# A change to a kernel

A Trainium2 kernel in raw Bass. Each change is traced through the code before it is run; then its result is given, and at the end why.

## The kernel

This version passes the check below. Parts that the changes do not touch are left out, as marked.

~~~python
from contextlib import ExitStack
import numpy as np
import concourse.bass as bass
from concourse import mybir
F32 = mybir.dt.float32
F32R = mybir.dt.float32r
I32, U32 = mybir.dt.int32, mybir.dt.uint32
ACT = mybir.ActivationFunctionType
ALU = mybir.AluOpType
AXX = mybir.AxisListType.X
P = 128
B, SEQ, D = 2, 1024, 128
NT = SEQ // P
AT = B * NT
CH = 512
NC = SEQ // CH
H, DH = 16, 64
NPAIR = H // 2
PAIRS = B * NPAIR
# ... lines 20 to 24 left out
BUFFER = [*range(NBUF), 0, 1, 2, *KQ_BUFS, 3, 4, 5, 0, 13, 1]
USE = [BUFFER[:n].count(b) for n, b in enumerate(BUFFER)]
NY = 6
LAST_KQ = max(n for n, b in enumerate(BUFFER) if b in KQ_BUFS)
ROW = M0 * P + M0 + M0 * D + D
O_B1, O_W2, O_B2 = M0 * P, M0 * P + M0, M0 * P + M0 + M0 * D
DI, NS, DTR, DCONV = 256, 16, 8, 4
# ... lines 32 to 37 left out
LO = 64
LN_EPS, NORM_EPS, GATE_EPS = 1e-5, 1e-4, 1e-6
F32_EPS = float(np.finfo(np.float32).eps)
HALF = [slice(0, LO), slice(LO, P)]
NPB = 10
CHUNKS = [("k", 0), ("q", 0), ("k", 1), ("q", 1)]
MAXES = [(t, c) for c in range(NC) for t in range(NT)]
HI_LO = ((0, 0), (0, 1), (1, 0))
LN_ATTN, LN_E0, LN_SSM, LN_E1 = 0, 2, 4, 6
DENSE = [(b, c, m) for b in range(B) for c in range(NC) for m in range(M1)]
LAG = 3
EARLY_UPS = 14
PRE_EW = 11
# ... lines 51 to 56 stand in the diff
FETCH_BEHIND = {6: 1, 7: 3, 8: 5, 9: 7, 10: 9, 11: 11, 12: 13}
SKIP_AT = {1: 14, 2: 11, 3: 11}
class Signal:
    def __init__(self, sem, step=1):
        self.sem, self.step, self.level, self.given = sem, step, {}, 0
    def plan(self, *event):
        self.level[event] = self.step * (len(self.level) + 1)
    def at(self, *event):
        return self.sem, self.level[event]
    def inc(self, *event):
        self.given += self.step
        assert self.level[event] == self.given, (event, self.level[event], self.given)
        return self.sem, self.step
class Chain:
    def __init__(self, sem):
        self.sem, self.n = sem, 0
    def inc(self):
        self.n += 1
        return self.sem, 1
    def now(self):
        return self.sem, self.n
class Banks:
    def __init__(self, banks, held, full, by_act=None, by_dve=None):
        self.banks, self.full, self.by = banks, full, {"act": by_act, "dve": by_dve}
# ... lines 81 to 104 left out
    def empty(self, *event):
        return self.by[self.who[event]].at(*event)
    def inc(self, *event):
        return self.by[self.who[event]].inc(*event)
class Taken:
    def __init__(self, taken):
        self.taken = taken
    def empty(self, *event):
        return self.taken.at(*event)
# ... lines 114 to 120 stand in the diff
         (10, 1, 5): [("logits", 0), ("choose", 0)], (11, 0, 4): [("expo", 0), ("alog",), ("total", 0), ("count", 0, 0)],
         (11, 1, 5): [("count", 0, 1)], (12, 0, 3): [("count", 0, 2)], (12, 1, 3): [("scatter", 0, 0), ("rate", 0)],
         (13, 0, 2): [("scatter", 0, 1)], (13, 0, 5): [("scatter", 0, 2)], (13, 0, 7): [("scatter", 0, 3)],
         (13, 1, 7): [("rows", 0, 0), ("rows", 0, 1)], (14, 0, 2): [("fetch", 0)], (14, 0, 5): [("turn", 0, 0), ("turned", 0, 0)],
         (14, 0, 7): [("fetch", 1), ("rows", 0, 2)], (14, 1, 2): [("fetch", 2)], (14, 1, 5): [("turn", 0, 1), ("turned", 0, 1)],
         (14, 1, 7): [("fetch", 3), ("rows", 0, 3)]}
LAST_EARLY = {0: [("turn", 0, 2), ("turned", 0, 2)] + [("fetch", n) for n in range(4, 8)],
              1: [("turn", 0, 3), ("turned", 0, 3), ("fetch", 8), ("fetch", 9)], 2: [("fetch", 10), ("fetch", 11)], 3: [("fetch", 12)]}
def turned(n):
    return [("lnturn", n, 0), ("lnturn", n, 1), ("lncopy", n, 0), ("lncopy", n, 1)]
def project(pair, chunk):
    return [("proj", pair, *chunk), ("lo", pair, *chunk)]
def largest(*maxes):
    return [step for m in maxes for step in (("max", *m), ("maxed", *m))]
def phase(pair, c):
    last, nxt, ahead = pair - 1, pair + 1, pair + 2
    maxes = [(nxt, *m) for m in MAXES[NT * c:NT * (c + 1)]]
    chunks = [chunk for chunk in CHUNKS[2 * c:2 * c + 2] if ahead < PAIRS and (ahead, *chunk) not in STAGED]
    first, second = ([*map(lambda chunk: project(ahead, chunk), chunks)] + [[], []])[:2]
    pv = [("pv", pair, c, j) for j in range(NT)]
    beside = [EARLY.get((pair, c, j), []) for j in range(NT)]
    order = []
    for j in range(NT):
        order += largest(maxes[j]) + [("score", pair, c, j)]
    if c == NC - 1:
        order.append(("cols", nxt))
    if last >= 0:
        order.append(("out", last, c))
    order += first[:1] + second[:1] + first[1:] + second[1:] + pv[:1] + [("values", nxt, c), ("valued", nxt, c)] + pv[1:2]
    order += beside[1] + ([("sumhalf", pair, 0)] if c == NC - 1 else [("sumhalf", last, NC - 1)] * (last >= 0))
    for j in range(2, NT):
        order += pv[j:j + 1] + beside[j] * (j < NT - 1) + [("row", nxt), ("rowed", nxt)] * (c == NC - 1 and j == 3)
    return order + [("take", pair, c)] + beside[NT - 1]
def bank_of(step):
    kind, pair, *k = step if len(step) > 1 else (*step, 0)
    if kind == "proj" and pair > 1 and (pair, *k) not in STAGED:
        return 2 + CHUNKS.index(tuple(k)) % 2
    return 4 if kind == "values" and pair else FIRST_BANKS.get(step)
def slot_of(step):
# ... lines 160 to 162 left out
    if kind == "score" and pair < LAST:
        return 1 + k[1] % 2
    if kind == "out" and pair < LAST - 1:
# ... lines 166 to 170 left out
def last_phase(f):
    pair, c, js = LAST, f // 2, range(NT // 2 * (f % 2), NT // 2 * (f % 2 + 1))
# ... lines 173 to 176 left out
    pv = [("pv", pair, c, j) for j in js]
# ... lines 178 to 195 left out
    for pair in range(LAST):
# ... lines 197 to 312 left out
    return K.staged.at(pair, what, c) if (pair, what, c) in STAGED else K.work.empty("proj", pair, what, c)
def rows_of(K, n):
    return K.act_rows if n in ACT_ROWS else K.ln_rows
def plan_all(K):
    work, X = K.work, K.X
    K.before_pv, O = {}, Taken(K.taken)
# ... lines 319 to 345 left out
        elif kind in ("sumhalf", "gdir"):
            work.plan("dve", *step, bank=bank_of(step))
        elif kind in ("proj", "row", "values"):
# ... lines 349 to 354 left out
        elif kind in ("lo", "rowed", "valued"):
# ... lines 356 to 376 left out
        elif kind in ("fc1", "xpj") and k[0]:
# ... lines 378 to 380 left out
        elif kind in FILLS:
            work.plan(FILLS[kind], *step, bank=EARLY_BANKS.get(step, 1 if kind == "readd" else None), now=False)
        elif kind in CHUNKED:
# ... lines 384 to 410 left out
def pe_turn_norm(K, pe, n, g):
    b, bank = n % 2, K.work.bank("ln", n, g)
# ... lines 413 to 415 left out
    if K.work.free("ln", n, g):
        pe.wait_ge(*K.work.free("ln", n, g))
    for t in range(4):
        ins = pe.transpose(bank[:, t * P:(t + 1) * P], K.xrows[:, b * NT + 4 * g + t, :], K.ident[:, :])
    ins.then_inc(*K.work.full.inc("ln", n, g))
def pe_score(K, pe, pair, c, j):
    A, slots = K.A, K.slots
    r, q, both, cs, js = pair % 3, pair % 2, slots.bank("score", pair, c, j), slice(c * CH, (c + 1) * CH), slice(j * P, (j + 1) * P)
# ... lines 424 to 427 left out
    wait_slot(K, pe, ("score", pair, c, j))
    for part, (left, right) in enumerate(((A.k_hi[r], A.q_hi[r]), (A.k_hi[r], A.q_lo[r]), (A.k_lo[r], A.q_hi[r]))):
        for s in range(2):
            pe.matmul(both[:, s, :], left[HALF[s], js], right[HALF[s], cs], start=(part == 0), stop=False)
    if c == 0 and j == 0:
        pe.wait_ge(A.guard_set[q], 32 * (pair // 2 + 1))
    for s in range(2):
        ins = pe.matmul(both[:, s, :], A.row_one[HALF[s], :], A.guard[q][HALF[s], cs], start=False, stop=True)
    ins.then_inc(*slots.full.inc("score", pair, c, j))
def pe_max(K, pe, pair, t, c):
    A, work, slots = K.A, K.work, K.slots
    r, both = pair % 3, slots.bank("max", pair, t, c)
    if t % 4 == 0:
        pe.wait_ge(*K.hi.at(pair, "k", c))
        pe.wait_ge(*K.hi.at(pair, "q", t * P // CH))
    wait_slot(K, pe, ("max", pair, t, c))
    for s in range(2):
        ins = pe.matmul(both[:, s, :], A.q_hi[r][HALF[s], t * P:(t + 1) * P], A.k_hi[r][HALF[s], c * CH:(c + 1) * CH],
                        start=True, stop=True)
    ins.then_inc(*slots.full.inc("max", pair, t, c))
def pe_pv(K, pe, pair, c, j):
    A = K.A
# ... lines 450 to 454 left out
    pe.wait_ge(*K.slots.empty("score", pair, c, j))
    for s in range(2):
        ins = pe.matmul(A.O[HALF[s], :], A.V[pair % 2][:, j, s * DH:(s + 1) * DH],
                        A.prob[unit(pair, c, j) % NPB][:, s * CH:(s + 1) * CH], start=(j == 0), stop=(j == NT - 1))
    ins.then_inc(*K.pv_done.inc(pair, c, j))
def pe_proj(K, pe, pair, what, c):
    A, work = K.A, K.work
    b, p = divmod(pair, NPAIR)
    w, bank = A.wk if what == "k" else A.wq, work.bank("proj", pair, what, c)
    if p == 0 and (what, c) == CHUNKS[0]:
        pe.wait_ge(*work.empty("ln", LN_ATTN + b, NT // 4 - 1))
    if pair == 0 and c == 0:
# ... lines 467 to 475 stand in the diff
    b, p = divmod(pair, NPAIR)
    if pair == 0 and h == 0:
        pe.wait_ge(*K.ld["wv"])
    if work.free("values", pair, h):
        pe.wait_ge(*work.free("values", pair, h))
    for t in range(4):
        for s in range(2):
            at = (4 * h + t) * P + s * LO
            ins = pe.matmul(work.bank("values", pair, h)[HALF[s], t * P:(t + 1) * P], K.xnT[:, b, at:at + LO],
                            A.wv[:, 2 * p * DH:(2 * p + 2) * DH], start=True, stop=True)
# ... lines 486 to 490 left out
def pe_sum_half(K, pe, pair, c):
    A, bank = K.A, K.work.bank("sumhalf", pair, c)
    pe.wait_ge(*added(K, pair, c, NT - 1))
    pe.wait_ge(*K.work.free("sumhalf", pair, c))
    for t in range(4):
        for s in range(2):
            for half in range(2):
                at = s * CH + t * P + half * LO
                ins = pe.matmul(bank[HALF[half], s * NT + 4 * c + t:s * NT + 4 * c + t + 1], A.psums[c][:, at:at + LO],
                                A.ones[:, :], start=True, stop=True)
    ins.then_inc(*K.work.full.inc("sumhalf", pair, c))
def pe_out(K, pe, pair, c):
    A, slots = K.A, K.slots
    p, both = pair % NPAIR, slots.bank("out", pair, c)
# ... lines 505 to 508 left out
    for t in range(4):
        for s in range(2):
            ins = pe.matmul(both[:, s, t * P:(t + 1) * P], A.oraw[HALF[s], (4 * c + t) * P:(4 * c + t + 1) * P],
                            A.wo[HALF[s], p * D:(p + 1) * D], start=True, stop=True)
# ... lines 513 to 517 left out
def pe_gate_rows(K, pe, b, c):
    bank = K.work.bank("xr", b, c)
    pe.wait_ge(*K.work.empty("ln", LN_E0 + b, NT // 4 - 1))
# ... lines 521 to 524 left out
    pe.matmul(bank, K.wred[:, :], K.xnT[:, b, c * CH:(c + 1) * CH], start=True, stop=True).then_inc(
        *K.work.full.inc("xr", b, c))
def pe_gate_logits(K, pe, b):
    bank = K.work.bank("logits", b)
# ... lines 529 to 533 left out
        ins = pe.matmul(bank[:, t * E0:(t + 1) * E0], K.xnT[:, b, t * P:(t + 1) * P], K.wgu[:, :], start=True, stop=True)
    ins.then_inc(*K.work.full.inc("logits", b))
def pe_total(K, pe, b):
    R, bank = K.R, K.work.bank("total", b)
# ... lines 538 to 543 left out
        ins = pe.matmul(bank[:, t * E0:TE + E0], R.all1[:, :], R.one[:, 0:TE + E0 - t * E0], start=False, stop=(t == NT))
    ins.then_inc(*K.work.full.inc("total", b))
def pe_turn(K, pe, b, g):
    R, bank, i = K.R, K.work.bank("turn", b, g), b * 4 + g
# ... lines 548 to 552 left out
        ins = pe.transpose(bank[:, t * P:(t + 1) * P], R.slot_rows[i % 2][:, t, :], K.ident[:, :])
    ins.then_inc(*K.work.full.inc("turn", b, g))
def pe_up(K, pe, n):
    R, bank = K.R, K.work.bank("up", n)
# ... lines 557 to 563 left out
        ins = pe.matmul(bank[:, m * P:(m + 1) * P], R.wts[BUFFER[n]][:, m * P:(m + 1) * P], R.slotT[:, j * P:(j + 1) * P],
                        start=True, stop=True)
    ins.then_inc(*K.work.full.inc("up", n))
def pe_down(K, pe, n):
    R, bank = K.R, K.work.bank("down", n)
# ... lines 569 to 572 left out
        ins = pe.matmul(bank[:, 0:D], R.hT[HIDDEN[n]][:, m, :], R.wts[BUFFER[n]][:, O_W2 + m * D:O_W2 + (m + 1) * D],
                        start=(m == 0), stop=(m == M0 - 1))
    ins.then_inc(*K.work.full.inc("down", n))
def pe_fc1(K, pe, b, c=None):
    X, work = K.X, K.work
    for c in range(NC) if c is None else (c,):
        if b:
            pe.wait_ge(*work.empty("ln", LN_SSM + b, c))
        elif c == 0:
            pe.wait_ge(*work.empty("ln", LN_SSM + b, NT // 4 - 1))
# ... lines 583 to 585 left out
        pe.matmul(work.bank("fc1", b, c), X.fc1[:, :], K.xnT[:, b, c * CH:(c + 1) * CH], start=True, stop=True).then_inc(
            *work.full.inc("fc1", b, c))
def pe_inp(K, pe, b, k):
    X, work = K.X, K.work
# ... lines 590 to 596 left out
    work, at = K.work, slice(NT + 4 * c, NT + 4 * c + 4)
# ... lines 598 to 602 left out
    X, work = K.X, K.work
    pe.wait_ge(*work.free("wturn"))
    for k in range(KI):
        ins = pe.transpose(work.bank("wturn")[:, k * P:(k + 1) * P], X.inp[:, k * P:(k + 1) * P], K.ident[:, :])
    ins.then_inc(*work.full.inc("wturn"))
def pe_turn_taps(K, pe, k):
    X, work = K.X, K.work
# ... lines 610 to 612 left out
        at = (k * DCONV + w) * P
        ins = pe.transpose(work.bank("wback", k)[:, w * P:(w + 1) * P], X.tmp[:, at:at + P], K.ident[:, :])
    ins.then_inc(*work.full.inc("wback", k))
def pe_mix(K, pe, k, w, c):
    X, work = K.X, K.work
# ... lines 618 to 621 left out
    ins = pe.matmul(work.bank("mix", k, c), X.taps[:, k * DCONV + w, :], X.h1T[:, w + c * CH:w + (c + 1) * CH], start=(w == 0), stop=(w == DCONV - 1))
    if w == DCONV - 1:
        ins.then_inc(*work.full.inc("mix", k, c))
def pe_xpj(K, pe, b, c=None):
    X, work = K.X, K.work
# ... lines 627 to 640 left out
        ins = pe.matmul(work.bank("xpj", b, c), X.xpj[:, k, :], X.u[b][:, k, c * CH:(c + 1) * CH],
                        start=(k == 0), stop=(k == KI - 1))
    ins.then_inc(*work.full.inc("xpj", b, c))
def pe_dtp(K, pe, b, k):
    X, work = K.X, K.work
# ... lines 646 to 666 left out
        ins = pe.matmul(X.gain[u % 2][:, c * CH:(c + 1) * CH], X.pickr[:, n:n + 1].broadcast_to([P, P]),
                        X.xdr[b][:, c * CH:(c + 1) * CH], start=True, stop=True)
# ... lines 669 to 680 left out
        ins = pe.matmul(X.Y[:, c * CH:(c + 1) * CH], K.ident[:, :], X.hc[u % 3][:, c * CH:(c + 1) * CH],
                        start=(u > 0 and n == 0), stop=(n == NS - 1))
# ... lines 683 to 700 left out
    X, work = K.X, K.work
# ... lines 702 to 710 left out
        ins = pe.matmul(work.bank("outp", b, c), X.outp[:, k, :], X.du[b][:, k, c * CH:(c + 1) * CH],
                        start=(k == 0), stop=(k == KI - 1))
    ins.then_inc(*work.full.inc("outp", b, c))
def pe_fc2(K, pe, b, c):
    X, work = K.X, K.work
# ... lines 716 to 719 left out
        ins = pe.matmul(work.bank("fc2", b, c)[:, t * P:(t + 1) * P], X.tmp[:, (4 * c + t) * P:(4 * c + t + 1) * P],
                        X.fc2[:, :], start=True, stop=True)
    ins.then_inc(*work.full.inc("fc2", b, c))
def pe_gate1(K, pe, b):
    pe.wait_ge(*K.work.empty("ln", LN_E1 + b, NT // 4 - 1))
# ... lines 725 to 728 left out
        ins = pe.matmul(K.work.bank("e1_gate", b)[:, t * E1:(t + 1) * E1], K.xnT[:, b, t * P:(t + 1) * P], K.Y.gw[:, :],
                        start=True, stop=True)
    ins.then_inc(*K.work.full.inc("e1_gate", b))
def pe_up1(K, pe, n):
    Y, work = K.Y, K.work
# ... lines 734 to 743 left out
    for i, (wi, xi) in enumerate(HI_LO):
        ins = pe.matmul(work.bank("up1", n), Y.w1s[wi][:, e, f * P:(f + 1) * P], Y.xs[b][xi][:, c * CH:(c + 1) * CH],
                        start=(i == 0), stop=(i == 2))
    ins.then_inc(*work.full.inc("up1", n))
def pe_down1(K, pe, n):
    Y, work = K.Y, K.work
    b, c, m = DENSE[n]
    bank = work.bank("sum1", b, c)
# ... lines 752 to 758 left out
    for i, (wi, hi) in enumerate(HI_LO):
        ins = pe.matmul(bank, Y.w2s[wi][:, m, :], Y.hr[n % 4][hi][:, :], start=(m == 0 and i == 0), stop=(m == M1 - 1 and i == 2))
# ... lines 761 to 765 left out
    Y, work = K.Y, K.work
# ... lines 767 to 770 left out
        ins = pe.transpose(work.bank("turn1", *LAST_ROWS)[:, t * P:(t + 1) * P], yT[:, t * P:(t + 1) * P], K.ident[:, :])
# ... lines 772 to 775 left out
        ins = pe.transpose(work.bank("up1", LAST_BANK)[:, t * P:(t + 1) * P], yT[:, t * P:(t + 1) * P], K.ident[:, :])
    ins.then_inc(*work.full.inc("turn1", *LAST_ROWS))
def pe_turn1(K, pe, b, c):
    Y, work = K.Y, K.work
# ... lines 780 to 785 left out
        ins = pe.transpose(work.bank("turn1", b, c)[:, t * P:(t + 1) * P], Y.yT[(b * NC + c) % 2][:, t * P:(t + 1) * P],
                           K.ident[:, :])
    ins.then_inc(*work.full.inc("turn1", b, c))
PE_STEPS = {"lnturn": pe_turn_norm, "score": pe_score, "max": pe_max, "pv": pe_pv, "proj": pe_proj, "values": pe_values,
# ... lines 790 to 792 left out
            "down1": pe_down1, "turn1": pe_turn1}
def pe_program(K, pe):
    for kind, *k in K.order:
        if kind in PE_STEPS:
            PE_STEPS[kind](K, pe, *k)
# ... lines 798 to 803 stand in the diff
    bias, hi = (A.bk, A.k_hi) if what == "k" else (A.bq, A.q_hi)
    act.wait_ge(*K.work.full.at("proj", pair, what, c))
    if pair == 0 and c == 0:
        act.wait_ge(*K.ld["b" + what])
    if pair > 2 and (what, c) == CHUNKS[0]:
        act.wait_ge(*K.slots.full.at("score", pair - 3, NC - 1, NT - 1))
    act.activation(hi[pair % 3][:, cs], K.work.bank("proj", pair, what, c), ACT.Identity, bias=bias[:, p:p + 1]).then_inc(
        *K.hi.inc(pair, what, c))
def staging(A, pair, what, c):
    i = STAGED.index((pair, what, c))
    return A.prob[i // 2][:, i % 2 * CH:(i % 2 + 1) * CH]
def act_full(K, act, pair, what, c):
    A = K.A
    p, bias = pair % NPAIR, A.bk if what == "k" else A.bq
    act.activation(staging(A, pair, what, c), K.work.bank("proj", pair, what, c), ACT.Identity, bias=bias[:, p:p + 1]).then_inc(
        *K.work.inc("proj", pair, what, c))
def act_score(K, act, pair, c, j):
    A, slots, n = K.A, K.slots, unit(pair, c, j)
    act.wait_ge(*slots.full.at("score", pair, c, j))
# ... lines 823 to 825 left out
        before, bc, bj = (n - NPB) // (NC * NT), (n - NPB) // NT % NC, (n - NPB) % NT
        act.wait_ge(*K.pv_done.at(before, bc, bj))
        act.wait_ge(*added(K, before, bc, max(bj, 1)))
    act.activation(A.prob[n % NPB][:, :], slots.bank("score", pair, c, j).rearrange("p s n -> p (s n)"), ACT.Exp,
                   scale=float(DH) ** -0.5).then_inc(*slots.inc("score", pair, c, j))
def act_take(K, act, pair, c):
    A = K.A
# ... lines 833 to 835 left out
    act.copy(A.oraw[:, c * CH:(c + 1) * CH], A.O).then_inc(*K.taken.inc(pair, c))
def act_rows(K, act, n):
# ... lines 838 to 841 left out
    for t in range(NT):
        ins = act.activation(K.xrows[:, b * NT + t, :], K.x[:, b * NT + t, :], ACT.Identity, scale=K.rstd[:, t:t + 1],
                             bias=K.shift[:, t:t + 1])
        if t % 4 == 3:
            ins.then_inc(*K.act_rows.inc(n, t // 4))
def act_readd(K, act, c):
    at = slice(NT + 4 * c, NT + 4 * c + 4)
    act.wait_ge(*K.work.full.at("readd", c))
    act.copy(K.x[:, at, :], K.work.bank("readd", c).rearrange("p (t d) -> p t d", d=D)).then_inc(*K.work.inc("readd", c))
def act_half_rows(K, act, g):
    act.wait_ge(K.X.rooted, g + 1)
    for t in range(4 * g, 4 * g + 4):
        ins = act.activation(K.xrows[:, NT + t, :], K.x[:, NT + t, :], ACT.Identity, scale=K.rstd[:, t:t + 1], bias=K.shift[:, t:t + 1])
    ins.then_inc(*K.act_rows.inc(LN_SSM + 1, g))
def act_means(K, act, g):
    act.wait_ge(*K.work.empty("readd", g))
    for t in range(4 * g, 4 * g + 4):
        ins = act.activation(K.xrows[:, NT + t, :], K.x[:, NT + t, :], ACT.Identity, scale=1.0 / D, accum_out=K.mv[:, t, 0:1])
    ins.then_inc(K.X.means_done, 1)
def act_squares(K, act, g):
    act.wait_ge(K.X.centred, g + 1)
    for t in range(4 * g, 4 * g + 4):
        ins = act.activation(K.xrows[:, NT + t, :], K.x[:, NT + t, :], ACT.Square, bias=K.shift[:, t:t + 1], accum_out=K.mv[:, t, 1:2])
    ins.then_inc(K.X.squares_done, 1)
def act_rescale(K, act, t):
# ... lines 867 to 870 left out
    act.activation(K.xrows[:, t, :], K.xrows[:, t, :], ACT.Copy, scale=K.score[:, t:t + 1]).then_inc(K.rescaled, 1)
# ... lines 872 to 874 left out
def act_gate_rows(K, act, b, c):
    act.wait_ge(*K.work.full.at("xr", b, c))
    act.copy(K.xnT[:, b, c * CH:(c + 1) * CH], K.work.bank("xr", b, c)).then_inc(*K.work.inc("xr", b, c))
def act_exps(K, act, b):
    R = K.R
    act.wait_ge(*K.work.empty("logits", b))
    act.activation(R.ex[:, :, :], R.lg[:, :, :], ACT.Exp).then_inc(R.ex_done, 1)
def act_turned(K, act, b, g):
    n = min(4, NSLOT - 4 * g)
# ... lines 884 to 889 stand in the diff
    rows, h = R.wts[BUFFER[n]], R.hT[HIDDEN[n]]
    act.wait_ge(*K.work.full.at("up", n))
    act.wait_ge(R.ld_wts[BUFFER[n]], 16 * (USE[n] + 1))
    users = [i for i in range(n) if HIDDEN[i] == HIDDEN[n]]
    if users:
        act.wait_ge(*K.work.full.at("down", users[-1]))
    for m in range(M0):
        ins = act.activation(h[:, m, :], K.work.bank("up", n)[:, m * P:(m + 1) * P], ACT.Gelu, bias=rows[:, O_B1 + m:O_B1 + m + 1])
    ins.then_inc(*K.work.inc("up", n))
def act_fc1(K, act, b, c=None):
    X, work = K.X, K.work
    for c in range(NC) if c is None else (c,):
        act.wait_ge(*work.full.at("fc1", b, c))
        act.activation(X.h1T[:, PAD + c * CH:PAD + (c + 1) * CH], work.bank("fc1", b, c), ACT.Identity, bias=X.fc1b[:, 0:1]).then_inc(
            *work.inc("fc1", b, c))
def act_inp(K, act, b, k):
    X, work = K.X, K.work
    for c in range(NC):
        bank = work.bank("inp", b, k, c)
        act.wait_ge(*work.full.at("inp", b, k, c))
        if k < KI:
            ins = act.copy(X.xc[:, k, PAD + c * CH:PAD + (c + 1) * CH], bank)
# ... lines 912 to 914 left out
def act_silu(K, act, b, k, c=None):
    X, work = K.X, K.work
# ... lines 917 to 923 left out
    act.activation(X.u[b][:, k, c * CH:(c + 1) * CH], work.bank("mix", k, c), ACT.Silu, bias=X.cb[:, k:k + 1]).then_inc(
# ... lines 925 to 930 left out
    X, bank = K.X, K.work.bank("wturn")
# ... lines 932 to 935 left out
        ins = act.activation(X.tmp[:, i * P:(i + 1) * P], bank[:, k * P:(k + 1) * P], ACT.Copy, scale=X.cw[:, k, w:w + 1])
    ins.then_inc(*K.work.inc("wturn"))
def act_taps(K, act, k):
    X = K.X
    act.wait_ge(*K.work.full.at("wback", k))
    act.copy(X.taps[:, k * DCONV:(k + 1) * DCONV, :], K.work.bank("wback", k).rearrange("p (w d) -> p w d", d=P)).then_inc(
        *K.work.inc("wback", k))
def act_xpj(K, act, b):
    X, work = K.X, K.work
    for c in range(NC):
        cs = slice(c * CH, (c + 1) * CH)
# ... lines 947 to 954 left out
        act.copy(X.xdr[b][:, cs], work.bank("xpj", b, c)).then_inc(*work.inc("xpj", b, c))
def act_dtp(K, act, b, k):
    X, work = K.X, K.work
    for c in range(NC):
        cs = slice(c * CH, (c + 1) * CH)
# ... lines 960 to 966 left out
        ins = act.activation(X.soft[b][k][:, cs], work.bank("dtp", b, k, c), ACT.Abs, bias=X.dtb[:, k:k + 1])
# ... lines 968 to 979 left out
def act_softlog(K, act, b, k):
# ... lines 981 to 983 left out
    act.activation(soft, soft, ACT.Ln, bias=1.0).then_inc(X.log_done, 1)
# ... lines 985 to 1003 left out
def act_leave(K, act, b, k):
    act.wait_ge(K.X.added, (b * KI + k + 1) * NS)
    act.wait_ge(K.X.gain_done, (b * KI + k + 1) * NS)
    act.copy(K.X.du[b][:, k, :], K.X.Y).then_inc(K.X.Y_taken, 1)
def act_outp(K, act, b, c):
    X, work = K.X, K.work
# ... lines 1010 to 1014 left out
    act.copy(X.tmp[:, c * CH:(c + 1) * CH], work.bank("outp", b, c)).then_inc(*work.inc("outp", b, c))
# ... lines 1016 to 1019 left out
def act_w1(K, act, e):
# ... lines 1021 to 1025 left out
    act.copy(K.Y.w1s[0][:, e, :], K.Y.ew1[:, e, :]).then_inc(K.Y.w_hi, 1)
def act_w2(K, act, e):
    ms = slice(e * F1 // P, (e + 1) * F1 // P)
    act.copy(K.Y.w2s[0][:, ms, :], K.Y.ew2[:, ms, :]).then_inc(K.Y.w_hi, 1)
def act_xhi(K, act, b, c):
    cs = slice(c * CH, (c + 1) * CH)
    act.wait_ge(*K.work.empty("ln", LN_E1 + b, NT // 4 - 1))
    act.copy(K.Y.xs[b][0][:, cs], K.xnT[:, b, cs]).then_inc(K.Y.x_hi, 1)
def act_gelu1(K, act, n):
# ... lines 1035 to 1040 left out
    if n < EARLY_UPS:
        act.wait_ge(*K.work.empty("up1", n))
        act.activation(Y.hf[n % 4][:, :], Y.pre[n], ACT.Gelu, bias=Y.eb1[:, m:m + 1]).then_inc(Y.early_gelu, 1)
        return
    act.wait_ge(*K.work.full.at("up1", n))
    act.activation(Y.hf[n % 4][:, :], K.work.bank("up1", n), ACT.Gelu, bias=Y.eb1[:, m:m + 1]).then_inc(*K.work.inc("up1", n))
def act_pre(K, act, n):
# ... lines 1048 to 1053 left out
    act.copy(Y.pre[n], K.work.bank("up1", n)).then_inc(*K.work.inc("up1", n))
def act_hi1(K, act, n):
# ... lines 1056 to 1058 left out
    act.copy(Y.hr[n % 4][0][:, :], Y.hf[n % 4][:, :]).then_inc(Y.h_hi, 1)
def act_sum1(K, act, b, c):
# ... lines 1061 to 1066 left out
    if (b, c) == LAST_ROWS:
        act.activation(Y.yT[i % 2][:, 0:2 * P], K.work.bank("sum1", b, c)[:, 0:2 * P], ACT.Identity, bias=Y.b2s[:, 0:1]).then_inc(
            Y.half_summed, 1)
        act.activation(Y.yT[i % 2][:, 2 * P:CH], K.work.bank("sum1", b, c)[:, 2 * P:CH], ACT.Identity, bias=Y.b2s[:, 0:1]).then_inc(
            *K.work.inc("sum1", b, c))
        return
    act.activation(Y.yT[i % 2][:, :], K.work.bank("sum1", b, c), ACT.Identity, bias=Y.b2s[:, 0:1]).then_inc(
# ... lines 1074 to 1077 left out
    eng.wait_ge(R.scattered[b], 16 * NT)
    if i >= 2:
        eng.wait_ge(*K.work.full.at("turn", *divmod(i - 2, 4)))
    slots = R.slots_in[b].rearrange("(j p) d -> p j d", p=P)
    eng.dma_start(R.slot_rows[i % 2][:, 0:n, :], slots[:, 4 * g:4 * g + n, :]).then_inc(R.ld_rows[i % 2], 16)
# ... lines 1083 to 1089 stand in the diff
             "e1_exp": act_exp1, "w1hi": act_w1, "w2hi": act_w2, "xhi": act_xhi, "gelu1": act_gelu1, "pre": act_pre, "hi1": act_hi1,
             "sum1": act_sum1}
def act_program(K, act):
    for kind, *k in K.order:
        if kind in ACT_STEPS:
            ACT_STEPS[kind](K, act, *k)
# ... lines 1096 to 1099 left out
def dve_moments(K, dve, n):
# ... lines 1101 to 1105 left out
    elif n < LN_SSM:
        dve.wait_ge(*K.slots.empty("out", b * NPAIR + NPAIR - 1, NC - 1))
# ... lines 1108 to 1112 left out
        ins = dve.bn_stats(K.stats[:, t, :], K.x[:, b * NT + t, :])
# ... lines 1114 to 1116 left out
        ins = dve.bn_aggr(K.mv[:, t, :], K.stats[:, t, :])
    ins.then_inc(K.ln_var, 1)
def dve_half_moments(K, dve, n):
    dve.wait_ge(*K.slots.empty("out", LAST, 0))
    for t in range(4):
        dve.bn_stats(K.stats[:, t, :], K.x[:, n % 2 * NT + t, :])
def dve_rows(K, dve, n):
# ... lines 1124 to 1127 left out
    for t in range(NT):
        ins = dve.tensor_scalar(K.xrows[:, b * NT + t, :], K.x[:, b * NT + t, :], K.mv[:, t, 0:1], K.rstd[:, t:t + 1],
                                ALU.subtract, ALU.mult)
        if t % 4 == 3:
            ins.then_inc(*K.ln_rows.inc(n, t // 4))
def dve_bias(K, dve, b):
# ... lines 1134 to 1136 left out
    dve.wait_ge(*rows_of(K, LN_ATTN + b).at(LN_ATTN + b, NT // 4 - 1))
    dve.tensor_tensor(xs, xs, A.bo[:, :].unsqueeze(1).broadcast_to([P, NT, D]), ALU.add).then_inc(A.biased, 1)
def dve_proj(K, dve, pair, what, c):
    A = K.A
    p, cs = pair % NPAIR, slice(c * CH, (c + 1) * CH)
    bias, hi, lo = (A.bk, A.k_hi, A.k_lo) if what == "k" else (A.bq, A.q_hi, A.q_lo)
    dve.wait_ge(*K.hi.at(pair, what, c))
    if pair == 0 and c == 0:
# ... lines 1145 to 1150 stand in the diff
    dve.tensor_reduce(K.A.mx[:, :, t, c], slots.bank("max", pair, t, c), AXX, ALU.max).then_inc(*slots.inc("max", pair, t, c))
def dve_cols(K, dve, pair):
    A = K.A
    dve.wait_ge(*K.slots.empty("max", pair, *MAXES[-1]))
    if pair:
# ... lines 1156 to 1165 left out
def dve_values(K, dve, pair, h):
    A = K.A
    p = pair % NPAIR
# ... lines 1169 to 1173 left out
    dve.tensor_tensor(A.V[pair % 2][:, 4 * h:4 * h + 4, :], K.work.bank("values", pair, h).rearrange("p (t d) -> p t d", d=P),
                      A.bv[:, 2 * p * DH:(2 * p + 2) * DH].unsqueeze(1).broadcast_to([P, 4, P]), ALU.add).then_inc(
# ... lines 1176 to 1183 left out
def dve_out(K, dve, pair, c):
    A, slots = K.A, K.slots
    tiles = [pair // NPAIR * NT + 4 * c + t for t in range(4)]
    dve.wait_ge(*K.work.empty("sumhalf", pair, c))
    dve.wait_ge(*slots.full.at("out", pair, c))
    if pair % NPAIR == 0:
        dve.wait_ge(A.biased, pair // NPAIR + 1)
    else:
        dve.wait_ge(*slots.empty("out", pair - 1, c))
    for s in range(2):
        for t, tile in enumerate(tiles):
# ... lines 1195 to 1218 left out
def dve_choose(K, dve, b):
# ... lines 1220 to 1229 left out
    dve.tensor_tensor(lg, logits, wide(R.top[:, :]), ALU.subtract).then_inc(*own.inc())
# ... lines 1231 to 1236 left out
def dve_rate(K, dve, b):
    own, score = K.dve_own, K.score[:, b * NT:(b + 1) * NT]
    dve.wait_ge(K.R.ex_done, b + 1)
    dve.tensor_reduce(score, K.R.ex[:, :, :], AXX, ALU.add).then_inc(*own.inc())
    dve.wait_ge(*own.now())
    dve.reciprocal(score, score).then_inc(K.scored, 1)
def dve_count(K, dve, b, part):
    R, own, bank = K.R, K.dve_own, K.work.bank("total", b)
    if part == 0:
# ... lines 1246 to 1255 left out
        dve.tensor_tensor(R.base[:, :], R.ctile[:, :], ntile, ALU.subtract).then_inc(*K.work.inc("total", b))
# ... lines 1257 to 1295 left out
def dve_late_sums(K, dve, pair, c, j):
# ... lines 1297 to 1300 left out
    dve.wait_ge(*K.slots.empty("score", pair, c, j))
# ... lines 1302 to 1324 left out
def dve_xdr(K, dve, b):
# ... lines 1326 to 1329 left out
    dve.tensor_tensor(X.xdr[b][LO:P, :], X.xd[LO:P, :], X.xdr[b][LO:P, :], ALU.subtract).then_inc(X.xdr_done, 1)
# ... lines 1331 to 1403 left out
def dve_gate_norm(K, dve, b):
# ... lines 1405 to 1413 left out
    dve.tensor_tensor(lg, lg, wide(g), ALU.subtract).then_inc(Y.top_done, 1)
# ... lines 1415 to 1430 left out
def split_rows(K, engine, b, c):
    Y, cs = K.Y, slice(c * CH, (c + 1) * CH)
    engine.wait_ge(Y.x_hi, b * NC + c + 1)
    engine.tensor_tensor(Y.xs[b][1][:, cs], K.xnT[:, b, cs], Y.xs[b][0][:, cs], ALU.subtract).then_inc(Y.x_split, 1)
# ... lines 1435 to 1447 left out
def dve_split1(K, dve, n):
    Y = K.Y
    hi, lo = Y.hr[n % 4]
    hidden_free(K, dve, n)
    if n >= EARLY_UPS:
        dve.wait_ge(*K.work.empty("up1", n))
        dve.tensor_copy(hi[:, :], Y.hf[n % 4][:, :]).then_inc(Y.h_hi, 1)
    dve.wait_ge(Y.h_hi, n + 1)
    dve.tensor_tensor(lo[:, :], Y.hf[n % 4][:, :], hi[:, :], ALU.subtract).then_inc(Y.h_split, 1)
def dve_added(K, dve, b, c):
# ... lines 1458 to 1464 left out
    for t in range(4):
        tt = 4 * c + t
        xs = K.x[:, b * NT + tt, :]
        if last and t == 2:
            ins.then_inc(Y.half_added, 1)
            dve.wait_ge(*K.work.full.at("turn1", b, c))
# ... lines 1471 to 1477 stand in the diff
             "fc2_out": dve_fc2, "e1_lg": dve_gate_sums, "e1_norm": dve_gate_norm, "e1_top": dve_gate_top, "xlo": dve_xlo,
             "b2s": dve_b2s, "split1": dve_split1, "added": dve_added}
def dve_program(K, dve):
    for kind, *k in K.order:
        if kind in DVE_STEPS:
            DVE_STEPS[kind](K, dve, *k)
# ... lines 1484 to 1533 left out
def pool_low(K, pool, pair, what, c):
    A, cs = K.A, slice(c * CH, (c + 1) * CH)
    hi, lo = (A.k_hi, A.k_lo) if what == "k" else (A.q_hi, A.q_lo)
    pool.wait_ge(*K.work.empty("proj", pair, what, c))
    pool.tensor_tensor(lo[pair % 3][:, cs], staging(A, pair, what, c), hi[pair % 3][:, cs], ALU.subtract).then_inc(
# ... lines 1539 to 1542 left out
def pool_score(K, pool, pair, c, j):
# ... lines 1544 to 1546 left out
    pool.wait_ge(*K.slots.empty("score", pair, c, j))
    if j == 1 and pair:
        pool.wait_ge(*K.work.full.at("sumhalf", pair - 1, c))
    if K.psum_done.given:
        pool.wait_ge(K.psum_done.sem, K.psum_done.given)
# ... lines 1552 to 1573 left out
def pool_xdr(K, pool, b):
    X = K.X
    if b:
        pool.wait_ge(*K.work.empty("xpj", b, NC - 1))
        pool.wait_ge(X.product_done, XDR_UNIT + 1)
        pool.tensor_tensor(X.xdr[b][LO:P, :], X.xd[LO:P, :], X.xdr[b][LO:P, :], ALU.subtract).then_inc(X.xdr_done, 1)
# ... lines 1580 to 1618 left out
def pool_w1(K, pool, e):
# ... lines 1620 to 1623 left out
    pool.tensor_tensor(Y.w1s[1][:, e, :], Y.ew1[:, e, :], Y.w1s[0][:, e, :], ALU.subtract).then_inc(Y.w1_split, 1)
def pool_w2(K, pool, e):
# ... lines 1626 to 1628 left out
    pool.tensor_tensor(Y.w2s[1][:, ms, :], Y.ew2[:, ms, :], Y.w2s[0][:, ms, :], ALU.subtract).then_inc(Y.w2_split, 1)
POOL_STEPS = {"full": pool_low, "halfroot": pool_half_root, "xdr": pool_xdr, "dt": pool_dt, "du": pool_du, "centre": pool_centre, "gated": pool_gated, "fc2bias": pool_fc2_bias, "xlo": pool_xlo, "lnroot": pool_root, "e1_root": pool_root1, "score": pool_score, "scatter": pool_scatter, "back": pool_back, "pad": pool_pad,
# ... lines 1631 to 1636 left out
def sp_first_loads(K, sp):
# ... lines 1638 to 1646 left out
    for name, t in (("wk", A.wk), ("wq", A.wq), ("bk", A.bk), ("bq", A.bq), ("wv", A.wv)):
# ... lines 1648 to 1662 left out
def sp_row(K, sp, pair):
    A, q = K.A, pair % 2
    sp.wait_ge(*K.work.empty("row", pair))
    if pair > 1:
        sp.wait_ge(*K.slots.full.at("score", pair - 2, NC - 1, NT - 1))
    for s in range(2):
        sp.dma_start(A.guard[q][s * LO:s * LO + 1, :].rearrange("o (t k) -> o t k", t=NT).bitcast(F32),
                     A.mrow[s * LO:s * LO + NT, :].bitcast(F32)).then_inc(A.guard_set[q], 16)
def sp_rows(K, sp, b, g):
    if b == 0:
        load_rows(K, sp, b, g)
def sp_fetch(K, sp, n):
# ... lines 1675 to 1680 stand in the diff
        sp.wait_ge(*K.slots.full.at("score", LAST - 1, NC - 1, NT - 1))
    elif BUFFER[n] == 13:
        sp.wait_ge(*K.slots.full.at("out", LAST, NC - 1))
    elif BUFFER[n] > 3:
        sp.wait_ge(*K.work.full.at("values", LAST, 1))
    if n in FETCH_BEHIND:
        sp.wait_ge(*K.slots.full.at("score", LAST, *divmod(FETCH_BEHIND[n], NT)))
# ... lines 1688 to 1739 left out
SP_STEPS = {"row": sp_row, "rows": sp_rows, "fetch": sp_fetch, "yrow": sp_yrow, "loads": sp_loads, "e1_load": sp_load_experts,
# ... lines 1741 to 1747 left out
def two_layer_program(nc, a, out):
    K, A, R, X, Y = Names(), Names(), Names(), Names(), Names()
    K.A, K.R, K.X, K.Y, K.a, K.out = A, R, X, Y, a, out
    with ExitStack() as ctx:
        def sem(name):
            return ctx.enter_context(nc.semaphore(name))
        def sems(name, n):
            return [sem(f"{name}{i}") for i in range(n)]
        def sb(name, shape, dt=F32, scope=ctx):
            return scope.enter_context(nc.sbuf_tensor(name, shape, dt))
        def signal(name):
            return Signal(sem(name))
# ... lines 1760 to 1771 left out
        K.hi, K.nmx_done, K.psum_done = signal("hi_written"), signal("max_negated"), signal("probs_added")
        K.pv_done, K.taken = signal("values_weighted"), signal("output_taken")
        K.ln_rows, K.act_rows = signal("rows_normed"), signal("rows_normed_act")
        K.ln_var, K.ln_root, K.psum_late = sem("ln_variance"), sem("ln_root"), signal("late_probs_added")
        K.wg_cleared, K.wg_sum, K.wg_root, K.wg_scaled = (sem("wg_" + n) for n in ("cleared", "sum", "root", "scaled"))
        K.dve_own, K.pool_own = Chain(sem("dve_own")), Chain(sem("pool_own"))
        K.back, K.stored, K.returned, K.scored = sems("row_returned", AT), sem("stored"), sem("returned"), sem("scored")
        K.rescaled, K.exponent_set, K.fc2_biased = sem("rescaled"), sem("exponent_set"), sem("fc2_biased")
        K.ld = {}
        for group in (("x0",), ("x1",), ("ident",), ("e0_wred",), ("e0_wg",), ("wk",), ("wq",), ("bk",), ("bq",), ("wv",), ("bv",),
                      ("wo",), ("bo",), ("alog",), ("e0_below", "e0_rank", "e0_steps", "e0_tiles", "e0_lane"), ("slots_zero", "slots_zero"),
                      ("fc1", "fc1b", "inp", "cw", "cb", "xpj", "dtp", "dtb", "pick"),
                      ("dsk", "outp", "fc2", "fc2b", "e1_gw", "e1_gb", "e1_rms", "e1_b1", "e1_b2"), ("e1_w1", "e1_w2")):
# ... lines 1785 to 1790 stand in the diff
        R.ld_rows, R.ld_wts, R.y_stored = sems("ld_rows", 2), sems("ld_wts", NBUF), sems("y_stored", NY)
        X.u_done, X.conv_done, X.xdr_done, X.dt_done, X.du_done, X.log_done = (
            sem(n) for n in ("u_done", "conv_done", "xdr_done", "dt_done", "du_done", "log_done"))
        X.abs_done, X.clipped, X.soft_exp = (sem(n) for n in ("abs_done", "clipped", "soft_exp"))
        X.B_done, X.gain_done, X.decay_done, X.state_done, X.product_done = (
            sem(n) for n in ("B_done", "gain_done", "decay_done", "state_done", "product_done"))
        X.C_stored, X.C_spread = sem("C_stored"), sems("C_spread", NCC)
        X.xd_taken, X.skip_done = (sem(n) for n in ("xd_taken", "skip_done"))
        X.means_done, X.centred, X.squares_done, X.rooted = (sem(n) for n in ("means_done", "centred", "squares_done", "rooted"))
        X.added, X.Y_taken, X.Y_gated, X.A_exp, X.A_done, X.pick_done, X.padded = (
            sem(n) for n in ("added", "Y_taken", "Y_gated", "A_exp", "A_done", "pick_done", "padded"))
        Y.w_hi, Y.w1_split, Y.w2_split, Y.x_hi, Y.x_split = (
            sem(n) for n in ("w_hi", "w1_split", "w2_split", "x_hi", "x_split"))
        Y.early_gelu = sem("early_gelu")
        Y.half_summed, Y.half_turned, Y.half_added = sem("half_summed"), sem("half_turned"), sem("half_added")
        Y.h_hi, Y.h_split, Y.down_done, Y.b2_done = (sem(n) for n in ("h_hi", "h_split", "down_done", "b2_done"))
        Y.ms_done, Y.rms_done, Y.top_done, Y.exp_done, Y.gated = (
            sem(n) for n in ("ms_done", "rms_done", "top_done", "exp_done", "gated"))
        K.x, K.xnT = sb("x", [P, AT, D]), sb("xnT", [P, B, SEQ])
        K.ident, K.xrows = sb("ident", [P, P]), sb("xrows", [P, AT, D])
        K.stats, K.mv = sb("stats", [P, NT, 6]), sb("mv", [P, NT, 2])
        K.rstd, K.std, K.exponent, K.shift = (sb(n, [P, NT]) for n in ("rstd", "std", "exponent", "shift"))
        K.wred, K.wg, K.wgsq = sb("e0_wred", [P, P]), sb("e0_wg", [P, P]), sb("e0_wgsq", [E0, GATE])
        K.wgn, K.wgu = sb("e0_wgn", [E0, 1]), sb("e0_wgu", [P, E0])
        K.posi, K.score, X.alog = sb("posi", [P, AT], I32), sb("score", [P, AT]), sb("alog", [P, KI, NS])
# ... lines 1816 to 1818 left out
        R.rank, R.steps, R.tiles = sb("e0_rank", [P, E0]), sb("e0_steps", [P, NT]), sb("e0_tiles", [P, NSLOT])
        R.lane, R.below, R.all1, R.zero = sb("e0_lane", [P, 1]), sb("e0_below", [P, P]), sb("e0_all1", [P, P]), sb("e0_zero", [P, D])
        R.lg, R.ex = (sb(f"e0_{n}", [P, NT, E0]) for n in ("shifted", "exps"))
        R.one, R.place, R.top, R.pos = sb("e0_onehot", [P, TE + E0]), sb("e0_place", [P, TE + E0]), sb("e0_top", [P, NT]), sb("e0_pos", [P, NT])
        R.cmp, R.cmp2 = sb("e0_cmp", [P, E0, NT]), sb("e0_cmp2", [P, NSLOT, E0])
# ... lines 1824 to 1831 stand in the diff
        def halves(t):
            return t[:, 0:KI * SEQ].rearrange("p (k n) -> p k n", k=KI)
        with ExitStack() as scope:
            def sba(name, shape, dt=F32):
                return sb(name, shape, dt, scope)
            A.wq, A.wk, A.wv, A.wo = (sba(n, [P, H * DH]) for n in ("wq", "wk", "wv", "wo"))
            A.bq, A.bk = sba("bq", [P, NPAIR]), sba("bk", [P, NPAIR])
            A.bv, A.bo, A.ones = sba("bv", [P, H * DH]), sba("bo", [P, D]), sba("ones", [P, 1])
            A.V = [sba(f"V{i}", [P, NT, 2 * DH]) for i in range(2)]
            first_kq = [sba(n, [P, SEQ], F32R) for n in ("k_hi", "k_lo", "q_hi", "q_lo")]
            A.guard, A.row_one = [sba(f"guard{q}", [P, SEQ], F32R) for q in range(2)], sba("row_one", [P, P], F32R)
# ... lines 1843 to 1846 left out
            A.oraw = sba("oraw", [P, SEQ])
            with ExitStack() as inner:
                other_kq = [[sb(f"{n}{r + 1}", [P, SEQ], F32R, inner) for n in ("k_hi", "k_lo", "q_hi", "q_lo")] for r in range(2)]
            kq_weights = sba("kq_wts", [P, len(KQ_BUFS) * ROW])
            A.k_hi, A.k_lo, A.q_hi, A.q_lo = ([first_kq[i], other_kq[0][i], other_kq[1][i]] for i in range(4))
        ew = sb("e1_w", [P, E1 * F1 + M1 * D])
# ... lines 1853 to 1856 left out
        Y.eb1, Y.eb2 = sb("e1_b1", [P, M1]), sb("e1_b2", [P, E1])
        Y.gw, Y.gb, Y.rms = sb("e1_gw", [P, E1]), sb("e1_gb", [P, E1]), sb("e1_rms", [P, E1])
        X.fc1, X.inp, X.fc1b = sb("fc1", [P, D]), sb("inp", [P, 2 * DI]), sb("fc1b", [P, 1])
        X.cw, X.cb, X.xpj = sb("cw", [P, KI, DCONV]), sb("cb", [P, KI]), sb("xpj", [P, KI, P])
        X.dtp, X.dtb = sb("dtp", [P, DI]), sb("dtb", [P, KI])
        X.dsk = sb("dsk", [P, KI])
        X.outp, X.fc2, X.fc2b = sb("outp", [P, KI, D]), sb("fc2", [P, D]), sb("fc2b", [P, D])
        X.pick, X.pickr = sb("pick", [P, 2 * NS]), sb("pickr", [P, 2 * NS], F32R)
        Y.lg1, Y.sq1 = sb("e1_lg", [P, NT, E1]), sb("e1_sq", [P, NT, E1])
        Y.s1, Y.gates = sb("e1_s1", [P, NT]), [sb(f"e1_gate{b}", [P, NT]) for b in range(B)]
        X.tmp, X.taps, X.skip = sb("tmp", [P, SEQ]), sb("taps", [P, KI * DCONV, P]), sb("skip", [P, KI, P])
        with ExitStack() as scope:
            X.h1T, X.xc, X.xd = sba("h1T", [P, PAD + SEQ]), sba("xc", [P, KI, PAD + SEQ]), sba("xd", [P, SEQ])
            X.u = [sba("u0", [P, KI, SEQ]), halves(weights[0])]
            X.zg = [sba("zg0", [P, KI, SEQ]), halves(weights[1])]
            X.dt = [sba("dt0", [P, KI, SEQ]), halves(R.slotT)]
            X.du = [sba("du0", [P, KI, SEQ]), halves(rows_and_h)]
            X.soft = [[X.tmp[:, :], X.xc[:, 0, 0:SEQ]] for _ in range(B)]
            X.C_rows = internal("C_rows", (B, NS, SEQ))
# ... lines 1876 to 1901 left out
def _layout(i):
# ... lines 1903 to 1905 left out
    cols = lambda v, k: v.reshape(k, P).T
# ... lines 1907 to 1934 left out
    rows = DTR + 2 * NS
# ... lines 1936 to 1959 left out
~~~

## The check

Each version is built for the chip and then run in the instruction-level simulator with its race detector on. The run must end, and the outputs must be finite and agree with the reference within bounds. A version can fail by a data race, a semaphore race, a deadlock, NaN or inf, wrong values, a read of memory that it has not written, or a refusal by the build. The simulator fills memory that was never written with NaN and refuses most reads of bytes that still belong to an earlier tile.

## Change 1, to the kernel above

~~~diff
--- before.py
+++ after.py
@@ -51,6 +51,7 @@
 LAST_ROWS, LAST_BANK = (B - 1, SEQ // CH - 1), B * (SEQ // CH) * M1 - 1
 ACT_ROWS, XDR_UNIT = (1, 2, 5, 6), 25
 LAST = PAIRS - 1
+PARTED = 5
 FFN_BANKS = (2, 3, 4, 5)
 HIDDEN = [n % 4 if n >= NSLOT + 5 else 2 + n % 2 for n in range(2 * NSLOT)]
 FETCH_TURN = {NSLOT + 3 + g: g for g in range(3)}
@@ -114,7 +115,9 @@
 class Names:
     pass
 EARLY = {(3, 0, 3): [("lnvar", 1), ("lnroot", 1)], (3, 1, 3): [("lnrows", 1)],
-         (4, 0, 3): [("lnturn", 1, 0), ("lncopy", 1, 0)], (4, 0, 5): [("lnturn", 1, 1), ("lncopy", 1, 1)], (5, 0, 3): [("bias", 1)],
+         (1, 0, 3): [("whi", "k")], (1, 0, 5): [("wlo", "k")], (1, 1, 5): [("whi", "q")], (1, 1, 6): [("wlo", "q")],
+         (2, 0, 3): [("xnhi", 0, 0), ("xnhi", 0, 1)], (2, 0, 5): [("xnlo", 0, 0), ("xnlo", 0, 1)], (5, 0, 3): [("bias", 1)],
+         (5, 1, 4): [("lnturn", 1, 0), ("lncopy", 1, 0), ("xnhi", 1, 0), ("xnlo", 1, 0)], (5, 1, 6): [("lnturn", 1, 1), ("lncopy", 1, 1), ("xnhi", 1, 1), ("xnlo", 1, 1)],
          (8, 1, 3): [("lnvar", 2), ("lnroot", 2)], (9, 0, 3): [("lnrows", 2)],
          (9, 1, 1): [("lnturn", 2, 0), ("lncopy", 2, 0)], (9, 1, 5): [("lnturn", 2, 1), ("lncopy", 2, 1)],
          (10, 0, 3): [("xr", 0, 0), ("xr_out", 0, 0)], (10, 0, 5): [("xr", 0, 1), ("xr_out", 0, 1)],
@@ -467,9 +470,17 @@
         pe.wait_ge(*K.ld["w" + what])
     if work.free("proj", pair, what, c):
         pe.wait_ge(*work.free("proj", pair, what, c))
-    for s in range(2):
-        ins = pe.matmul(bank[HALF[s], :], w[:, (2 * p + s) * DH:(2 * p + s + 1) * DH], K.xnT[:, b, c * CH:(c + 1) * CH],
-                        start=True, stop=True)
+    if pair < PARTED:
+        for s in range(2):
+            ins = pe.matmul(bank[HALF[s], :], w[:, (2 * p + s) * DH:(2 * p + s + 1) * DH], K.xnT[:, b, c * CH:(c + 1) * CH],
+                            start=True, stop=True)
+    else:
+        if pair == PARTED and c == 0:
+            pe.wait_ge(A.w_parted, 1 + (what == "q"))
+        pe.wait_ge(A.x_parted, b * NC + c + 1)
+        for i, (wi, xi) in enumerate(HI_LO):
+            ins = pe.matmul(bank, A.w_parts[what][wi][:, 2 * p * DH:(2 * p + 2) * DH], A.x_parts[xi][:, c * CH:(c + 1) * CH],
+                            start=(i == 0), stop=(i == 2))
     ins.then_inc(*work.full.inc("proj", pair, what, c))
 def pe_values(K, pe, pair, h):
     A, work = K.A, K.work
@@ -798,6 +809,13 @@
 def act_copy_norm(K, act, n, g):
     act.wait_ge(*K.work.full.at("ln", n, g))
     act.copy(K.xnT[:, n % 2, g * CH:(g + 1) * CH], K.work.bank("ln", n, g)).then_inc(*K.work.inc("ln", n, g))
+def act_weight_high(K, act, what):
+    A = K.A
+    act.copy(A.w_parts[what][0], (A.wk if what == "k" else A.wq)[:, :]).then_inc(A.w_high, 1)
+def act_norm_high(K, act, b, c):
+    if b:
+        act.wait_ge(*K.work.full.at("proj", NPAIR - 1, *CHUNKS[-1]))
+    act.copy(K.A.x_parts[0][:, c * CH:(c + 1) * CH], K.xnT[:, b, c * CH:(c + 1) * CH]).then_inc(K.A.x_high, 1)
 def act_proj(K, act, pair, what, c):
     A = K.A
     p, cs = pair % NPAIR, slice(c * CH, (c + 1) * CH)
@@ -884,6 +902,8 @@
     act.wait_ge(*K.work.full.at("turn", b, g))
     if b:
         act.wait_ge(*K.work.full.at("up", 4 * g + n - 1))
+    elif g == 0:
+        act.wait_ge(*K.work.full.at("proj", LAST, *CHUNKS[-1]))
     act.copy(K.R.slotT[:, 4 * g * P:(4 * g + n) * P], K.work.bank("turn", b, g)[:, 0:n * P]).then_inc(*K.work.inc("turn", b, g))
 def act_gelu(K, act, n):
     R = K.R
@@ -1083,7 +1103,7 @@
 def act_rows_load(K, act, b, g):
     if b == 1:
         load_rows(K, act, b, g)
-ACT_STEPS = {"rows": act_rows_load, "lnrows": act_rows, "readd_out": act_readd, "halfrows": act_half_rows, "means": act_means, "squares": act_squares, "rescale": act_rescale, "lncopy": act_copy_norm, "proj": act_proj, "full": act_full, "score": act_score, "take": act_take,
+ACT_STEPS = {"whi": act_weight_high, "xnhi": act_norm_high, "rows": act_rows_load, "lnrows": act_rows, "readd_out": act_readd, "halfrows": act_half_rows, "means": act_means, "squares": act_squares, "rescale": act_rescale, "lncopy": act_copy_norm, "proj": act_proj, "full": act_full, "score": act_score, "take": act_take,
              "gsum": act_gdir, "xr_out": act_gate_rows, "expo": act_exps, "turned": act_turned, "gelu": act_gelu,
              "fc1_out": act_fc1, "inp_out": act_inp, "silu": act_silu, "skip": act_skip, "wscale": act_scale_taps, "wback_out": act_taps, "xpj_out": act_xpj, "dtp_out": act_dtp, "decay": act_decay,
              "softexp": act_softexp, "softlog": act_softlog, "alog": act_alog, "unit": act_unit, "leave": act_leave, "outp_out": act_outp,
@@ -1145,6 +1165,14 @@
         dve.wait_ge(*K.ld["b" + what])
     dve.scalar_tensor_tensor(out=lo[pair % 3][:, cs], in0=K.work.bank("proj", pair, what, c), scalar=bias[:, p:p + 1],
                              in1=hi[pair % 3][:, cs], op0=ALU.add, op1=ALU.subtract).then_inc(*K.work.inc("proj", pair, what, c))
+def dve_weight_low(K, dve, what):
+    A = K.A
+    dve.wait_ge(A.w_high, 1 + (what == "q"))
+    dve.tensor_tensor(A.w_parts[what][1], (A.wk if what == "k" else A.wq)[:, :], A.w_parts[what][0], ALU.subtract).then_inc(A.w_parted, 1)
+def dve_norm_low(K, dve, b, c):
+    A, cs = K.A, slice(c * CH, (c + 1) * CH)
+    dve.wait_ge(A.x_high, b * NC + c + 1)
+    dve.tensor_tensor(A.x_parts[1][:, cs], K.xnT[:, b, cs], A.x_parts[0][:, cs], ALU.subtract).then_inc(A.x_parted, 1)
 def dve_max(K, dve, pair, t, c):
     slots = K.slots
     dve.wait_ge(*slots.full.at("max", pair, t, c))
@@ -1471,7 +1499,7 @@
         ins = dve.scalar_tensor_tensor(out=xs, in0=(K.work.bank("up1", LAST_BANK) if last and t >= 2 else K.work.bank("turn1", b, c))[:, t * P:(t + 1) * P],
                                        scalar=Y.gates[b][:, tt:tt + 1], in1=xs, op0=ALU.mult, op1=ALU.add)
     ins.then_inc(*K.work.inc("turn1", b, c))
-DVE_STEPS = {"lnvar": dve_moments, "lnhalf": dve_half_moments, "lnrows": dve_rows, "bias": dve_bias, "lo": dve_proj, "maxed": dve_max, "pv": dve_late_sums, "cols": dve_cols,
+DVE_STEPS = {"wlo": dve_weight_low, "xnlo": dve_norm_low, "lnvar": dve_moments, "lnhalf": dve_half_moments, "lnrows": dve_rows, "bias": dve_bias, "lo": dve_proj, "maxed": dve_max, "pv": dve_late_sums, "cols": dve_cols,
              "rowed": dve_row, "valued": dve_values, "sumhalf": dve_sum_half, "out": dve_out, "gsum": dve_gate_squares, "gscale": dve_gate_scale, "gdir": dve_gdir, "choose": dve_choose,
              "rate": dve_rate, "count": dve_count, "yrow": dve_yrow, "return": dve_return, "conv": dve_conv, "xpj_take": dve_xpj_take, "xdr": dve_xdr,
              "dtp_out": dve_dtp_first, "dtp_max": dve_dtp_max, "dt": dve_dt, "gain0": dve_gain0, "pick": dve_pick, "alog": dve_alog, "unit": dve_unit, "output": dve_output,
@@ -1675,6 +1703,8 @@
     R = K.R
     b, j = divmod(n, NSLOT)
     sp.wait_ge(R.owned, b + 1)
+    if n < 4:
+        sp.wait_ge(*K.work.full.at("proj", LAST, *CHUNKS[-1]))
     if USE[n]:
         sp.wait_ge(*K.work.empty("down", max(i for i in range(n) if BUFFER[i] == BUFFER[n])))
     elif BUFFER[n] in KQ_BUFS:
@@ -1785,6 +1815,7 @@
             loaded = sem("ld_" + group[0])
             for name in group:
                 K.ld[name] = (loaded, 16 * len(group))
+        A.w_high, A.w_parted, A.x_high, A.x_parted = (sem(n) for n in ("weights_high", "weights_parted", "norm_high", "norm_parted"))
         A.guard_set, A.cleared, A.biased = sems("guard_set", 2), sem("cleared"), sem("biased")
         R.zeroed, R.one_cleared, R.ex_done = (sem(n) for n in ("zeroed", "one_cleared", "ex_done"))
         R.placed, R.owned, R.scattered = sem("placed"), sem("owned"), sems("scattered", B)
@@ -1824,8 +1855,12 @@
         R.ctile, R.base = (sb(f"e0_{n}", [P, E0]) for n in ("ctile", "base"))
         R.owner, R.owneri = sb("e0_owner", [P, NSLOT]), [sb(f"e0_owneri{b}", [P, NSLOT], I32) for b in range(B)]
         R.yrow = [sb(f"e0_y{i}", [P, D]) for i in range(NY)]
+        with ExitStack() as inner:
+            A.w_parts = {what: [sb(f"w{what}_{n}", [P, SEQ], F32R, inner)[:, :] for n in ("hi", "lo")] for what in "kq"}
         weights = [sb(f"e0_wts{i}", [P, 2 * ROW]) for i in range(2)]
         R.wts = [weights[i // 2][:, i % 2 * ROW:(i % 2 + 1) * ROW] for i in range(4)]
+        with ExitStack() as inner:
+            A.x_parts = [sb(f"xn_{n}", [P, SEQ], F32R, inner)[:, :] for n in ("hi", "lo")]
         R.slotT, rows_and_h = sb("slotT", [P, KI * SEQ]), sb("slot_rows_h", [P, KI * SEQ])
         R.slot_rows = [rows_and_h[:, i * CH:(i + 1) * CH].rearrange("p (t d) -> p t d", d=D) for i in range(2)]
         R.hT = [rows_and_h[:, i * CH:(i + 1) * CH].rearrange("p (m n) -> p m n", n=P) for i in range(4)]
~~~

### Trace

1. The diff, hunk by hunk.
 - `PARTED = 5`: a pair threshold.
 - `EARLY`: `whi`/`wlo` in pair 1, `xnhi`/`xnlo` for b=0 in pair 2. `lnturn`/`lncopy` for n=1 move from pair 4 to (5,1,4) and (5,1,6), each followed by `xnhi` and `xnlo`.
 - `pe_proj`: from pair 5 on, three F32R matmuls on `w_parts` and `x_parts`, with waits on `w_parted` and `x_parted`.
 - ACT: `act_weight_high`, `act_norm_high`, which increment `w_high`, `x_high`.
 - `act_turned`: a wait before `slotT` is written for b=0, g=0.
 - `ACT_STEPS`: two entries.
 - DVE: `dve_weight_low`, `dve_norm_low`, then two `DVE_STEPS` entries.
 - `sp_fetch`: for n < 4, a wait on the last projection.
 - Four semaphores; `w_parts` laid under `weights`, `x_parts` under `slotT`, through inner stacks.

2. Step placement. `phase` emits `beside[1]`, then `beside[j]` for j = 2..6, then `beside[7]`. The new keys use j = 3, 4, 5, 6, so all are emitted. Each new kind has a table entry on its engine. `plan_all` is mostly left out; the new steps use plain semaphores and need no planned level in the printed lines.

3. Are the weight parts ready before use? `act.copy(A.w_parts[what][0], ...)` runs at (1,0,3) for k and (1,1,5) for q, giving `w_high` 1 then 2. DVE waits `1 + (what == "q")` and raises `w_parted` to 1 and 2. PE's first reader is pair 5, projected in phase 3 since `ahead = pair + 2`. It waits at c == 0 for 1 (k) and 2 (q). The values agree, and later PE matmuls follow in issue order.
 ACT reads `wk`/`wq` with no load wait of its own. The pair 0 projection on PE waits `K.ld["w" + what]`, and ACT waited that projection's `full` in `act_proj`, so the load is ordered before.

4. Operand legality. `bank` is [128, 512] fp32, one bank. The stationary slice is [128, 128] and the moving one [128, 512], both F32R. The flags are `start=(i == 0)`, `stop=(i == 2)`, one group. `HI_LO` gives hi·hi, hi·lo, lo·hi; the omitted lo·lo is second order. Columns `2 * p * DH:(2 * p + 2) * DH` reproduce the two former halves on partitions 0–63 and 64–127. The values should stay close to the reference.

5. Memory overlays. `w_parts` is four tensors of 1024 × 4 = 4096 B, 16 KiB per partition. `weights` is two tensors of `2 * ROW`; M0 is not printed as a number. `x_parts` is 2 × 4096 = 8192 B; `slotT` is KI × 1024 × 4, and DI = 256 makes KI = 2 if KI is DI // P, again 8192 B.
 Who writes the overlaid bytes first? Fetches 0..3 fill the four `R.wts` in `weights`; each waits the full of `("proj", LAST, *CHUNKS[-1])`, PE's last read of `w_parts`. Later users of those buffers come after them. `slotT` is first written by `act_turned(0, 0)`, with the same wait; later groups follow on ACT. If `w_parts` were larger than `weights`, its tail would spill into `slotT` and beyond; the `slotT` part carries the same guard. The overlays close.

6. `x_parts` for b=0. `xnhi` (0,0), (0,1) at (2,0,3) read `xnT[:, 0]`, which ACT's own `lncopy` wrote. Is that write complete? `pe_proj` of pair 0 waits `work.empty("ln", LN_ATTN + b, NT // 4 - 1)`, that is g=1, and ACT has since waited for that projection's `full`. The chain ACT → PE → ACT orders copy before read. `x_high` reaches 2, DVE waits 1 and 2, `x_parted` reaches 2, and pair 5's PE waits `b * NC + c + 1` = 1 and 2. Closed.

7. `x_parts` reuse for b=1. Pair 7 is the last b=0 reader; its `("q", 1)` is projected in phase (5,1), before that phase's pv steps. `act_norm_high` waits `("proj", NPAIR - 1, *CHUNKS[-1])`, pair 7, before overwriting. DVE's overwrite of `x_parts[1]` follows through `x_high` 3 and 4. PE waits 3 and 4 for pair 8, projected in phase 6. The write-after-read is covered.

8. The source for b=1. Who writes `xnT[:, 1, 0:512]` before `xnhi` (1,0) reads it? On ACT, (5,1,4) issues, back to back:
 `act.copy(K.xnT[:, n % 2, g * CH:(g + 1) * CH], K.work.bank("ln", n, g)).then_inc(*K.work.inc("ln", n, g))`
 with n=1, g=0, then the wait of step 7, then
 `act.copy(K.A.x_parts[0][...], K.xnT[:, b, c * CH:(c + 1) * CH])` with b=1, c=0.
 Is there a wait on `work.empty("ln", 1, 0)`? None in `act_norm_high`. Could the pair 7 wait carry it? That projection is issued before `lnturn` (1,0) on PE and needs nothing from the copy, so its level can be met long before the copy finishes. `lnturn`, `lncopy` and `xnhi` sit adjacent in one EARLY list, so no other ACT step lies between.

9. Does ACT's queue order supply the missing edge? The queue is strict FIFO for issue. The Trainium skill's VectorE page says same-engine read-after-write is not made safe by the pipeline flush, and reports a stale ScalarE accumulator output when used by the next instruction. The two need a wait that follows from the copy's completion, or an explicit drain, between them. The kernel's own equivalent shows the form: `act_xhi` reads `xnT` after ACT's copies and waits `work.empty("ln", LN_E1 + b, NT // 4 - 1)`; `act_exps` waits `empty("logits")` likewise.

10. The second group at (5,1,6) repeats it for columns 512..1023: `lncopy` (1,1) then `xnhi` (1,1), with the pair 7 wait already met. `dve_norm_low` also reads `xnT` on `x_high` alone, whose increment is attached to the second copy. PE's own wait on `ln` empties at pair 8 comes too late to order either of ACT's reads.

11. The moved transposes: `lnrows` (1) stays at (3,1,3), before phase 5. `bias` at (5,0,3) waits on the rows and changes `x`, not `xrows`. The first b=1 projection (pair 8) is in phase 6 and values for pair 8 in phase 7, both after (5,1,6). No deadlock appears: pair 7's projection precedes the waiting ACT step.

12. Weighing. Weight parts, overlays, counts and operand shapes close. What remains is ACT's read of `xnT[:, 1]` immediately after ACT's own write with no completion wait, present on every schedule since the two are adjacent in program order. A detector that asks for a semaphore between them should report unordered accesses in SBUF before any value is compared. The forecast is a data race; the residual doubt is whether the detector takes ACT's in-order queue as ordering.

Verdict before the run: it fails with a data race (chance of passing: 27 in 100).

### Result

The version failed with a data race.

~~~text
RaceCondition: Single-core race (core 0)
READ(xnT) without proper synchronization with prior op WRITE(xnT) which is Activation instruction #164, but this READ is only synchronized with Activation instructions through #163.
Prior Instruction I-8880 : ACT TensorCopy wait:S[pe_full]>=68 out=[dt.float32@xnT_set+1024:[[2048, 128], [1, 512]]] in=[dt.float32@psum_set+2560:[[4096, 128], [1, 512]]]  update:S[act_emptied]++1
Current Instruction I-8882 : ACT TensorCopy wait:S[pe_full]>=64 out=[dt.float32r@xn_hi_set:[[1024, 128], [1, 512]]] in=[dt.float32@xnT_set+1024:[[2048, 128], [1, 512]]]  update:S[norm_high]++1
~~~

## Trying a fix

Steps 8 and 9 found it. Prior #164 (I-8880) is `lncopy` (1, 0), which writes xnT+1024 and raises `act_emptied`; I-8882 is `xnhi` (1, 0), which reads those bytes after `pe_full` >= 64, the pair 7 projection, while its ACT knowledge ends at #163. The read needs `empty("ln", LN_ATTN + b, c)`.

~~~diff
--- before.py
+++ after.py
@@ -816,4 +816,5 @@
     if b:
         act.wait_ge(*K.work.full.at("proj", NPAIR - 1, *CHUNKS[-1]))
+    act.wait_ge(*K.work.empty("ln", LN_ATTN + b, c))
     act.copy(K.A.x_parts[0][:, c * CH:(c + 1) * CH], K.xnT[:, b, c * CH:(c + 1) * CH]).then_inc(K.A.x_high, 1)
 def act_proj(K, act, pair, what, c):
~~~

The added wait asks for completion of the exact copy that fills the same 512 columns, for both chunks and both values of b. `dve_norm_low` inherits the order through `x_high`. The copy is issued earlier on ACT, so its increment cannot depend on the wait and no deadlock follows; no count or space changes. The doubt that remains is a second fault behind the first, in the overlays or in the left-out bank planning for the moved steps. Chance of passing: 86 in 100.

The patched version passed the check.

The run confirms that the build ends with no race reported and outputs within bounds; the patched version was not run on a chip. The wait cures the fault and keeps every part of the change. It gives up any overlap between each `lncopy` of b=1 and its `xnhi`. For b=0 it repeats an order that already came through PE, so putting it under `if b:` would serve too.

## Why change 1 failed

A read of SBUF on ACT or DVE of what the same engine has just written needs an order that follows from the write's completion: a wait on its increment or on that of a later compute instruction of the engine, a wait on another engine's event that came after that engine waited on such an increment, as for b=0, or an explicit drain. The place in the queue does not supply it. The message applies the rule, and the Trainium skill's VectorE page says that the DRAIN after an op does not make a same-engine read-after-write safe. Before the change ACT never read `xnT` here: the reader was PE, which waited on `empty("ln", ...)` at the first chunk.

Whether a chip would read stale values is unclear. The measured stale reads are a per-partition scalar (also a ScalarE accumulator used as scale) and a read of the tail just written. Here 512 columns are reread in the order written, a case the measurements named do not include.

The trace in hindsight. Step 8 decided it, naming the adjacent ACT copies and the missing wait on `work.empty("ln", 1, 0)`; steps 9 and 12 drew the right verdict from it. Two side remarks do not hold. Step 5's fallback is wrong: `x_parts` is laid right after `weights`, so a tail of `w_parts` past `weights` would lie under `x_parts`, which is live at the same time, and the guard on `slotT` would not cover that. Step 9's second example is not a same-engine one: `act_exps` reads `R.lg`, which `dve_choose` on DVE appears to write.

Step 12's doubt, whether the detector takes ACT's queue as ordering, is settled: it does not. The report covers (1,0) only; step 10's repeat at (1,1) was not run to a report, and the added line stands before that read too, and before the `x_high` increment on which `dve_norm_low` waits. Step 5 took KI from `DI // P` and left M0 open, and step 2 left `plan_all` unread; the patched version shows that nothing there fails the check.

To carry over. When a new ACT step is placed right after the ACT step that writes its input, look for a wait on that write's own completion increment, or on an event that follows such a wait on another engine; a wait on an event that does not depend on the write does not supply it.
